# A change to a kernel

A Trainium2 kernel in raw Bass. Each change is traced through the code before it is run; then its result is given, and at the end why.

## The inputs

From the reference program:

~~~python
kernel_name = 'mk_vit_tower_postln_d2_tok_img256_r4_d77a67'
~~~

The reference program's inputs, by name, type and shape:

~~~text
x: float32 [8, 1, 1024, 64]
L0_tok_d_gamma_batched: float32 [1024, 1024]
L0_tok_Wq: float32 [64, 64]
L0_tok_bq: float32 [64]
L0_tok_Wk: float32 [64, 64]
L0_tok_bk: float32 [64]
L0_tok_Wv: float32 [64, 64]
L0_tok_bv: float32 [64]
L0_tok_Wo: float32 [64, 64]
L0_tok_bo: float32 [64]
L0_tok_prelu_a: float32 []
L0_attn_in_proj_w: float32 [256, 64]
L0_attn_conv_w: float32 [128, 1, 4]
L0_attn_conv_b: float32 [128]
L0_attn_sel_w: float32 [48, 128]
L0_attn_dt_w: float32 [128, 16]
L0_attn_dt_b: float32 [128]
L0_attn_A: float32 [128, 16]
L0_attn_D_param: float32 [128]
L0_attn_out_w: float32 [64, 128]
L0_ffn_gate_w: float32 [64, 16]
L0_ffn_gate_b: float32 [16]
L0_ffn_w1: float32 [16, 64, 128]
L0_ffn_w2: float32 [16, 64, 128]
L0_ffn_w3: float32 [16, 128, 64]
L1_attn_w_qkv: float32 [192, 64]
L1_attn_w_proj: float32 [64, 64]
L1_attn_b_proj: float32 [64]
L1_attn_rel_bias: float32 [127]
L1_ffn_route_id: int32 [64]
L1_ffn_Wi: float32 [128, 64]
L1_ffn_bi: float32 [128]
L1_ffn_Wr: float32 [2, 16, 128, 128]
L1_ffn_br: float32 [2, 16, 128]
L1_ffn_Ws: float32 [2, 1, 128, 128]
L1_ffn_bs: float32 [2, 1, 128]
L1_ffn_Wo: float32 [64, 128]
L1_ffn_bo: float32 [64]
~~~

## The kernel

This version passes the check below. Parts that the changes do not touch are left out, as marked.

~~~python
from contextlib import ExitStack
import numpy as np
import concourse.bass as bass
from concourse import mybir
F32 = mybir.dt.float32
BF16 = mybir.dt.bfloat16
I32 = mybir.dt.int32
ALU = mybir.AluOpType
ACT = mybir.ActivationFunctionType
AX = mybir.AxisListType
P = 128
B, T, D = 8, 1024, 64
PAIRS = B // 2
NT = T // P
CH = 512
NC = T // CH
NCH = 256
NN = T // NCH
E = 128
NS = 16
NX = 16
HID = 128
WS, H, HD = 64, 8, 8
NW = T // WS
LAYERS = 2
EPS = 1e-5
SUM_STEPS = 6
WCOL = HID + 1
# ... lines 29 to 37 stand in the diff
    gated=4 * NX, summed=4 * (NX - 1),
    q_zero=2, aq_ps=NC, ak_ps=NC, av_ps=2, q_blocks=2 * NC, k_blocks=H, k_blocks_late=H, v_blocks=4, att_ps=NW, biased=NW, row_max=NW,
    shifted=NW, att_exp=NW, probT_ps=NW, probT_sb=NW, pv_ps=NW, normed=NW, outT_ps=NW // 2, outT_sb=NW // 2,
# ... lines 41 to 44 left out
def build_tower(nc, i, out):
    with ExitStack() as ctx:
        def sb(name, shape, dt=F32):
            return ctx.enter_context(nc.sbuf_tensor(name, shape, dt))
        sem = {n: ctx.enter_context(nc.semaphore(n)) for n in PER}
        loaded = ctx.enter_context(nc.semaphore("loaded"))
        zeroed = ctx.enter_context(nc.semaphore("zeroed"))
        fold_ps = ctx.enter_context(nc.semaphore("fold_ps"))
        fold_sb = ctx.enter_context(nc.semaphore("fold_sb"))
        mix_loaded = ctx.enter_context(nc.semaphore("mix_loaded"))
        decay_loaded = [ctx.enter_context(nc.semaphore(f"decay_loaded{s}")) for s in range(NT)]
        table_loaded = ctx.enter_context(nc.semaphore("table_loaded"))
# ... lines 57 to 62 stand in the diff
        dve_chain = ctx.enter_context(nc.semaphore("dve_chain"))
        act_chain = ctx.enter_context(nc.semaphore("act_chain"))
        pair_done = ctx.enter_context(nc.semaphore("pair_done"))
        decayT = sb("decayT", [P, NT, T])
        wq_bd = sb("wq_bd", [P, P])
        wk_bd = sb("wk_bd", [P, P])
        wvo_bd = sb("wvo_bd", [P, P])
        wvT = sb("wvT", [D, D])
# ... lines 71 to 77 stand in the diff
        w_dt = sb("w_dt", [P, E])
        gate_bd = sb("gate_bd", [P, 2 * NX])
        w_a = sb("w_a", [P, 2, NX, HID], BF16)
# ... lines 81 to 95 left out
        ident = consts[:, 0:P]
        centre = consts[:, P:2 * P]
        average = consts[:, 2 * P:3 * P]
        head_mask = consts[:, 3 * P:3 * P + H]
        order = consts[:, 3 * P + H:3 * P + H + NX]
        VEC = {n: k for k, n in enumerate(i["vec_names"])}
# ... lines 102 to 110 stand in the diff
        h = [even, odd, even, odd, even]
# ... lines 112 to 118 stand in the diff
        dt = steps[:, 0:2 * T].rearrange("p (g t) -> p g t", g=2)
        u = steps[:, 2 * T:4 * T].rearrange("p (g t) -> p g t", g=2)
# ... lines 121 to 130 stand in the diff
        x_b = xc[:, 1, :].bitcast(BF16).rearrange("p (g t) -> p g t", g=2)
        x_part = zs[:, 0, :].bitcast(BF16).rearrange("p (k t) -> p k t", k=2)
        x_left = zs[:, 1, :]
# ... lines 134 to 146 left out
        ps = ctx.enter_context(nc.psum_tensor("ps", [P, 8, CH], F32))
        def banks(k, n=2):
            return ps[:, k:k + n, :].rearrange("p a b -> p (a b)")
# ... lines 150 to 167 left out
        def c_slot(k):
            return scratch[:, 4 + k % 2]
        def hs_slot(k):
            return scratch[:, 6 + k % 3]
        def hc_slot(k):
            return scratch[:, 9 + k % 3]
        def gated_out(k):
            return scratch[:, 6 + k % 2, 0:4 * D].rearrange("p (a b) -> p a b", a=4)
        def ffn_in(l, g):
            return scratch[:, 2 * l + g]
        RES_BANK = (0, 0, 6, 4)
# ... lines 179 to 184 left out
        def at(pair, name, n):
            return pair * PER[name] + n
# ... lines 187 to 191 left out
        def _(sp):
            sp.wait_ge(zeroed, 1)
            for dst, src in [(wq_bd[0:D, 0:D], i["wq"]), (wq_bd[D:P, D:P], i["wq"]),
# ... lines 195 to 197 left out
                             (sel_dt[:, :], i["sel_dt"]), (dt_wT[:, :], i["dt_wT"]), (consts[:, :], i["consts"])]:
                sp.dma_start(dst, src).then_inc(mix_loaded, 16)
            sp.dma_start(xT[:, :], i["x_first"]).then_inc(sem["x_loaded"], 16)
# ... lines 201 to 207 stand in the diff
                (aq_bd[0:D, 0:D], i["aqT"]), (aq_bd[D:P, D:P], i["aqT"]),
                (ak_bd[0:D, 0:D], i["akT"]), (ak_bd[D:P, D:P], i["akT"]),
# ... lines 210 to 214 left out
            sp.dma_start(table_dram, table).then_inc(sem["stored"], 16)
            def move(pair, more):
                sp.wait_ge(sem["h_ready"], at(pair, "h_ready", NN))
                sp.wait_ge(sem["stored"], 16)
                if more:
                    sp.dma_start(xT[:, :], i["x_next"][:, bass.ts(pair, T)]).then_inc(sem["x_loaded"], 16)
# ... lines 221 to 228 left out
                sp.dma_start(out[:, bass.ts(pair, T)], h[4][:, :]).then_inc(sem["stored"], 16)
# ... lines 230 to 232 left out
            sp.wait_ge(sem["stored"], 16 * (PAIRS + 1))
        @block.gpsimd
        def _(pool):
            pool.memset(wq_bd[:, :], 0.0)
            pool.memset(wk_bd[:, :], 0.0)
            pool.memset(gate_bd[:, :], 0.0)
            pool.memset(aq_bd[:, :], 0.0)
# ... lines 240 to 250 stand in the diff
                pool.tensor_tensor(wsT[:, l, :], wsT[:, l, :], ident, ALU.add).then_inc(shared_ready, 1)
            pool.wait_ge(mix_loaded, 16 * MIX_LOADS)
            pool.wait_ge(shared_ready, LAYERS)
            for l in range(LAYERS):
                t = table[:, l, :, 0:HID]
                pool.tensor_tensor(t, t, wsT[:, l, :].unsqueeze(1).to_broadcast([P, NX, HID]), ALU.add)
# ... lines 257 to 262 stand in the diff
            for k in range(1, SUM_STEPS):
                half //= 2
                pool.wait_ge(out_centred, k)
                pool.tensor_tensor(out_sum[:, :, 0:half], out_sum[:, :, 0:half], out_sum[:, :, half:2 * half],
                                   ALU.add).then_inc(out_centred, 1)
# ... lines 268 to 271 left out
            pool.tensor_tensor(to_model[:, :, :], to_model[:, :, :],
                               out_sum[:, :, 0:1].to_broadcast([P, NX + 4, D]),
                               ALU.subtract).then_inc(out_centred, 1)
            pool.wait_ge(table_ready, LAYERS)
            pool.wait_ge(w12_loaded, 16 * 4)
            for m in range(2):
                w = w12[m].rearrange("p a b -> p (a b)").rearrange("p (e c) -> p e c", e=NX)
                left = scratch[:, 10:12].rearrange("p a b -> p (a b)").rearrange("p (e c) -> p e c", e=NX)
                pool.tensor_scalar(w_a[:, m], w, 1.0, 1.0, ALU.mult, ALU.mult).then_inc(w12_split, 1)
                pool.wait_ge(w12_split, 5 * m + 1)
                pool.tensor_tensor(left, w, w_a[:, m], ALU.subtract).then_inc(w12_split, 1)
                pool.wait_ge(w12_split, 5 * m + 2)
                pool.tensor_scalar(w_b[:, m], left, 1.0, 1.0, ALU.mult, ALU.mult).then_inc(w12_split, 1)
                pool.wait_ge(w12_split, 5 * m + 3)
                pool.tensor_tensor(w_c[0][0:D, m], left[0:D], w_b[0:D, m], ALU.subtract)
                pool.tensor_scalar(w_c[1][0:D, m], w_a[0:D, m], 1.0, 1.0, ALU.mult, ALU.mult).then_inc(w12_split, 1)
                pool.wait_ge(w12_split, 5 * m + 4)
                pool.tensor_tensor(w_c[1][D:P, m], left[D:P], w_b[D:P, m], ALU.subtract)
# ... lines 290 to 295 stand in the diff
                        pool.wait_ge(sem["scanned"], at(pair, "scanned", k + 1))
                        pool.wait_ge(sem["c_sb"], at(pair, "c_sb", k + 1))
                        if k >= 3:
                            pool.wait_ge(sem["y_summed"], at(pair, "y_summed", k - 2))
                        pool.tensor_tensor(hc_slot(k), hs_slot(k), c_slot(k),
                                           ALU.mult).then_inc(sem["hc_ready"], 1)
                own, other = slice(D, P), slice(0, D)
# ... lines 303 to 309 left out
                for k in range(4, 4 * NX):
# ... lines 311 to 315 left out
                    pool.tensor_tensor(a, a, gated_out(k), ALU.add).then_inc(sem["summed"], 1)
                for w in range(NW):
# ... lines 318 to 320 left out
                    pool.tensor_tensor(
# ... lines 322 to 324 left out
                        ALU.subtract).then_inc(sem["shifted"], 1)
        @block.tensor
        def _(pe):
# ... lines 328 to 332 left out
            pe.matmul(ps[:, 2, 0:E], sel_dt[:, :], dt_wT[:, :], start=True, stop=True).then_inc(fold_ps, 1)
            pe.wait_ge(fold_sb, 1)
            with pe.Fori(0, PAIRS) as pair:
                mm = pe.matmul
# ... lines 337 to 342 left out
                for c in range(NC):
                    mm(ps[:, c, :], wq_bd[:, :], xT[:, c * CH:(c + 1) * CH], start=True, stop=True)\
                        .then_inc(sem["q_ps"], 1)
                pe.wait_ge(pair_done, pair + 1)
                for c in range(NC):
                    mm(ps[:, 2 + c, :], wk_bd[:, :], xT[:, c * CH:(c + 1) * CH], start=True, stop=True)\
                        .then_inc(sem["k_ps"], 1)
                for t in range(NT):
                    m = mm(ps[:, 6 + t // 4, (t % 4) * P:(t % 4 + 1) * P], xT[:, t * P:(t + 1) * P], wvo_bd[:, :],
                           start=True, stop=True)
                    if t % 4 == 3:
                        m.then_inc(sem["vw_ps"], 1)
                def scores(k):
                    g, s = divmod(k, NT)
                    half = slice(D * g, D * g + D)
                    pe.wait_ge(sem["qk_sb"], at(pair, "qk_sb", 2 * NC))
                    if k >= 2:
                        pe.wait_ge(sem["masked"], at(pair, "masked", k - 1))
                    for c in range(NC):
                        m = mm(ps[:, 2 * (k % 2) + c, :], qk[half, 1, s * P:(s + 1) * P],
                               qk[half, 0, c * CH:(c + 1) * CH], start=True, stop=True)
                    m.then_inc(sem["scores"], 1)
# ... lines 365 to 415 stand in the diff
                        m = mm(ps[:, 2 * (k % 2) + c, :], pick[:, n:n + 1].to_broadcast([P, P]),
                               bc[:, g, c * CH:(c + 1) * CH], start=True, stop=True)
# ... lines 418 to 423 stand in the diff
                        m = mm(ps[:, 4 + c, :], pick[:, NS + n:NS + n + 1].to_broadcast([P, P]),
                               bc[:, g, c * CH:(c + 1) * CH], start=True, stop=True)
                    m.then_inc(sem["c_ps"], 1)
                def sum_states(k):
# ... lines 428 to 434 stand in the diff
                        m = mm(ps[:, 6 + c, :], ident, hc_slot(k)[:, c * CH:(c + 1) * CH],
                               start=(n == 0), stop=(n == NS - 1))
# ... lines 437 to 439 left out
                for k in range(2 * NS + LAG):
# ... lines 441 to 444 left out
                    if k == 2 * NS + LAG - 1:
                        pe.wait_ge(sem["dbu_ready"], at(pair, "dbu_ready", 2 * NS))
# ... lines 447 to 464 left out
                def hidden(k):
# ... lines 466 to 471 left out
                    cols = slice(c * CH, (c + 1) * CH)
# ... lines 473 to 477 left out
                pe.wait_ge(w12_split, 10)
# ... lines 479 to 493 left out
                pe.wait_ge(sem["summed"], at(pair, "summed", 4 * (NX - 1)))
                for t in range(NT):
                    m = mm(ps[:, t // 4, (t % 4) * P:(t % 4 + 1) * P],
                           acc[:, t, :, :].rearrange("p a b -> p (a b)"), ident, start=False, stop=True,
                           skip_group_check=True)
# ... lines 499 to 517 left out
                def att_scores(w):
                    c = w // (NW // NC)
                    pe.wait_ge(sem["q_blocks"], at(pair, "q_blocks", 2 * NC if w else 2))
# ... lines 521 to 549 left out
                def att_proj(m_):
                    pe.wait_ge(sem["outT_sb"], at(pair, "outT_sb", m_ + 1))
                    for ww in range(2):
                        col = (2 * m_ + ww) * WS
                        for g in range(2):
                            m = mm(ps[D * g:D * g + D, 6 + col // CH, col % CH:col % CH + WS], projT[:, ww, :],
                                   att_outT(m_)[:, g * WS:(g + 1) * WS], start=False, stop=True,
                                   skip_group_check=True)
# ... lines 558 to 599 left out
        def _(act):
# ... lines 601 to 612 left out
            act.activation(w_dt[:, :], ps[:, 2, 0:E], ACT.Copy).then_inc(fold_sb, 1)
            with act.Fori(0, PAIRS) as pair:
                count[0] = 0
                def then(ins):
                    link(act, act_chain, per, pair, count, ins)
                def norm(k):
                    for c in range(NN):
# ... lines 620 to 622 left out
                        act.activation(sq[:, c * NCH:(c + 1) * NCH], norm_chunk(RES_BANK[k], c), ACT.Square,
                                       bias=res_bias(k) if k >= 2 else 0.0).then_inc(sem["squared"], 1)
                    for c in range(NN):
                        cols = slice(c * NCH, (c + 1) * NCH)
                        act.wait_ge(sem["var_ps"], at(pair, "var_ps", NN * k + c + 1))
                        then(act.activation(rs[:, cols], ps[:, VAR_BANKS[k][c], 0:NCH], ACT.Ln, bias=v("eps")))
                        act.activation(rs[:, cols], rs[:, cols], ACT.Exp, scale=-0.5).then_inc(sem["rstd"], 1)
                for c in range(NC):
                    act.wait_ge(sem["q_ps"], at(pair, "q_ps", c + 1))
                    act.activation(qk[:, 0, c * CH:(c + 1) * CH], ps[:, c, :], ACT.Identity, bias=v("bq"))\
                       .then_inc(sem["qk_sb"], 1)
                for c in range(NC):
# ... lines 635 to 666 stand in the diff
                        act.wait_ge(sem["hc_ready"], at(pair, "hc_ready", k - 1))
                    act.activation(c_slot(k), banks(4), ACT.Copy).then_inc(sem["c_sb"], 1)
                norm(0)
                act.wait_ge(sem["top_diff"], at(pair, "top_diff", 1))
                act.activation(g2[:, :], g2[:, :], ACT.Exp).then_inc(sem["top_exp"], 1)
                for k in range(4 * NX):
# ... lines 673 to 675 left out
                    act.activation(scratch[:, k % 2, 0:CH], ps[:, k % 2, :], ACT.Silu).then_inc(sem["silu_ready"], 1)
# ... lines 677 to 679 left out
                for hh in range(H):
                    act.activation(kb[:, 0:NW // 2, hh, :], ps[:, 2, :].rearrange("p (a b) -> p a b", b=WS), ACT.Copy,
                                   scale=head_mask[:, hh:hh + 1]).then_inc(sem["k_blocks"], 1)
                for c in range(NC):
                    act.wait_ge(sem["aq_ps"], at(pair, "aq_ps", c + 1))
                    for g in range(2):
                        half = slice(D * g, D * g + D)
                        act.activation(qb[half, NW // 2 * c:NW // 2 * (c + 1), D * g:D * g + WS],
                                       ps[half, c, :].rearrange("p (a b) -> p a b", b=WS), ACT.Copy,
                                       scale=float(HD) ** -0.5).then_inc(sem["q_blocks"], 1)
                for s in range(NW + 4):
                    if s < NW:
# ... lines 692 to 694 left out
                        act.activation(att_prob(s), att_shift(s), ACT.Exp).then_inc(sem["att_exp"], 1)
                    if 0 <= s - 1 < NW:
# ... lines 697 to 700 left out
                        act.activation(att_probT(w), ps[:, 2 + w % 2, :], ACT.Copy).then_inc(sem["probT_sb"], 1)
# ... lines 702 to 709 left out
                for g in range(2):
                    act.wait_ge(sem["f_in_ps"], at(pair, "f_in_ps", g + 1))
                    act.activation(ffn_in(0, g), banks(2 * g), ACT.Relu, bias=v("bi")).then_inc(sem["f0_ready"], 1)
# ... lines 713 to 722 left out
        def _(dve):
            dve.wait_ge(padded, 1)
# ... lines 725 to 728 left out
            with dve.Fori(0, PAIRS) as pair:
                count, per = [0], DVE_CHAIN
                def then(ins):
                    link(dve, dve_chain, per, pair, count, ins)
                def norm(k):
                    for c in range(NN):
                        cols = slice(c * NCH, (c + 1) * NCH)
                        r = norm_chunk(RES_BANK[k], c)
                        dve.wait_ge(sem["rstd"], at(pair, "rstd", NN * k + c + 1))
                        if k >= 2:
                            dve.scalar_tensor_tensor(out=h[k + 1][:, cols], in0=r, scalar=res_bias(k), in1=rs[:, cols],
                                                     op0=ALU.add, op1=ALU.mult).then_inc(sem["h_ready"], 1)
# ... lines 741 to 743 left out
                        if k == 0:
# ... lines 745 to 747 left out
                            dve.tensor_copy(x_part[:, 1, cols], x_left[:, cols]).then_inc(sem["x_low"], 1)
                for c in range(2):
                    dve.wait_ge(sem["vw_ps"], at(pair, "vw_ps", c + 1))
# ... lines 751 to 808 stand in the diff
                for k in range(2 * NS):
                    g, n = divmod(k, NS)
# ... lines 811 to 813 left out
                    dve.wait_ge(sem["dbu_ready"], at(pair, "dbu_ready", k + 1))
                    if k >= 3:
                        dve.wait_ge(sem["hc_ready"], at(pair, "hc_ready", k - 2))
                    dve.tensor_tensor_scan(hs_slot(k), dA_slot(k), dbu_slot(k), 0.0,
                                           ALU.mult, ALU.add).then_inc(sem["scanned"], 1)
# ... lines 819 to 828 stand in the diff
                dve.tensor_copy(x_a[0:D, 0, :], x_part[0:D, 0, :])
                dve.tensor_copy(x_b[0:D, 0, :], x_part[0:D, 0, :])
# ... lines 831 to 862 left out
                def gate(k):
# ... lines 864 to 868 left out
                    dve.tensor_tensor(gated_out(k) if e else acc[:, 4 * c:4 * c + 4, g, :],
                                      ps[:, 4 + k % 2, 0:4 * D].rearrange("p (a b) -> p a b", a=4),
                                      gates_v[:, 4 * c:4 * c + 4, g, e:e + 1].to_broadcast([P, 4, D]),
                                      ALU.mult).then_inc(sem["gated"], 1)
                for k in range(4 * NX):
# ... lines 874 to 876 left out
                    dve.tensor_tensor(scratch[:, 3 + k % 3, 0:CH], scratch[:, k % 2, 0:CH], ps[:, 2 + k % 2, :],
                                      ALU.mult).then_inc(sem["hidden"], 1)
# ... lines 879 to 881 left out
                for g in range(2):
                    dve.wait_ge(sem["gated"], at(pair, "gated", 4 * NX))
# ... lines 884 to 886 left out
                for hh in range(H):
                    dve.tensor_scalar(kb[:, NW // 2:NW, hh, :], ps[:, 3, :].rearrange("p (a b) -> p a b", b=WS),
                                      head_mask[:, hh:hh + 1], None, ALU.mult).then_inc(sem["k_blocks_late"], 1)
                dve.wait_ge(sem["av_ps"], at(pair, "av_ps", 2))
                av = banks(4).rearrange("p (w g hp d) -> p w g hp d", w=NW, g=2, hp=H // 2)
                for a in range(2):
                    half = slice(D * a, D * a + D)
                    for g in range(2):
                        dve.tensor_copy(vb[half, :, :, g, a, 0:HD], av[half, :, g, :, :]).then_inc(sem["v_blocks"], 1)
                def att_norm(m_):
# ... lines 897 to 900 left out
                    for g in range(2):
                        half = slice(D * g, D * g + D)
# ... lines 903 to 905 left out
                    for g in range(2):
                        half = slice(D * g, D * g + D)
# ... lines 908 to 931 left out
                    m.then_inc(sem["l0_second" if l == 0 else "l1_second"], 1)
                norm(3)
# ... lines 934 to 942 stand in the diff
    import concourse.bacc as _bacc
    from concourse import mybir as _mybir
# ... lines 945 to 947 left out
    def col(x):
        x = x.reshape(-1)
# ... lines 950 to 956 stand in the diff
    )
    names, columns = [], []
    for n, x in vecs.items():
        names += [n] + [f"{n}_{k}" for k in range(1, x.shape[1])]
# ... lines 961 to 967 stand in the diff
    head = (part[:, None] % D // HD == _np.arange(H)[None, :]).astype(f32)
    consts = _np.concatenate([
        _np.eye(P, dtype=f32), _np.eye(P, dtype=f32) - same / D, same / D, head,
        _np.broadcast_to(NX - _np.arange(NX, dtype=f32), (P, NX))], axis=1)
# ... lines 972 to 977 stand in the diff
    br = a["L1_ffn_br"].transpose(2, 0, 1)[..., None]
    xT = a["x"].reshape(2, PAIRS, T, D).transpose(0, 3, 1, 2).reshape(P, PAIRS * T)
    arrays = dict(
        x_first=xT[:, 0:T], x_next=xT[:, T:],
# ... lines 982 to 988 stand in the diff
        aqT=qkv[0:D].T, akT=qkv[D:2 * D].T, avT=qkv[2 * D:3 * D].T, projT=a["L1_attn_w_proj"].T,
        fiT=a["L1_ffn_Wi"].T, foT=a["L1_ffn_Wo"].T, wsT=a["L1_ffn_Ws"].reshape(LAYERS, HID, HID).transpose(2, 0, 1),
# ... lines 991 to 995 left out
    for name, x in arrays.items():
        x = _np.ascontiguousarray(x)
        maps[f"in_{name}"] = x
        ins[name] = nc.dram_tensor(f"in_{name}", x.shape, _mybir.dt.from_np(x.dtype), kind="ExternalInput").ap()
# ... lines 1000 to 1005 left out
~~~

## The check

Each version is built for the chip and then run in the instruction-level simulator with its race detector on. The run must end, and the outputs must be finite and agree with the reference within bounds. A version can fail by a data race, a semaphore race, a deadlock, NaN or inf, wrong values, a read of memory that it has not written, or a refusal by the build. The simulator fills memory that was never written with NaN and refuses most reads of bytes that still belong to an earlier tile.

## Change 1, to the kernel above

~~~diff
--- before.py
+++ after.py
@@ -29,9 +29,9 @@
 PER = dict(
     x_loaded=16, w_routed=16 * LAYERS * 2 * NT, stored=16,
     q_ps=NC, k_ps=NC, vw_ps=2, qk_sb=2 * NC, vw_sb=2, scores=2 * NT, masked=2 * NT, retained=2 * NT,
-    y_ready=2, yT_ps=2, h0_ready=2,
-    xin_ps=2, xin_sb=2, z_ps=2, z_ready=2, conv_ready=2, xc_ready=2, sel_ps=2, dt_ps=2, sel_hi=2, sel_split=2,
-    dt_neg=2, dt_ln=2, dt_ready=2, u_ready=2,
+    y_pos=2 * NC, y_neg=2 * NC, h0_ready=2 * NC, taps_ready=4,
+    xin_ps=2, z_ps=2, z_ready=2, xc_ready=2, sel_ps=2, dt_ps=2, sel_hi=2, sel_split=2,
+    dt_read=2, dt_ln=2, dt_ready=1, dt_late=1, u_ready=1, u_late=1,
     b_ps=2 * NS, c_ps=2 * NS, dA_ready=2 * NS, c_sb=2 * NS, dbu_ready=2 * NS, scanned=2 * NS, hc_ready=2 * NS,
     y_summed=2 * NS, y_read=2, gated_y=2,
     logit_ps=1, x_low=NN, x_split=1, x_split_g1=1, top_diff=1, top_exp=1, hh_ps=4 * NX, silu_ready=4 * NX, hidden=4 * NX, expert_ps=4 * NX,
@@ -57,6 +57,7 @@
         w12_loaded = ctx.enter_context(nc.semaphore("w12_loaded"))
         w12_split = ctx.enter_context(nc.semaphore("w12_split"))
         padded = ctx.enter_context(nc.semaphore("padded"))
+        conv_folded = ctx.enter_context(nc.semaphore("conv_folded"))
         out_centred = ctx.enter_context(nc.semaphore("out_centred"))
         shared_ready = ctx.enter_context(nc.semaphore("shared_ready"))
         table_ready = ctx.enter_context(nc.semaphore("table_ready"))
@@ -71,7 +72,8 @@
         wo_tok = sb("wo_tok", [D, D])
         vec = sb("vec", [P, i["vec"].shape[1]])
         rows = sb("rows", [P, i["rows"].shape[1]])
-        in_proj = sb("in_proj", [P, 2, 2 * E])
+        in_z = sb("in_z", [P, 2, E])
+        in_x = sb("in_x", [P, 2, 2, E])
         selT = sb("selT", [P, P])
         sel_dt = sb("sel_dt", [NS, E])
         dt_wT = sb("dt_wT", [NS, E])
@@ -102,9 +104,8 @@
         def v(name, k=0):
             return vec[:, VEC[name] + k:VEC[name] + k + 1]
         vo_row = sb("vo_row", [P, P])
-        bo_row = rows[:, 0:D]
-        gate_row = rows[:, D:D + NX]
-        rel_row = rows[:, D + NX:D + NX + WS]
+        gate_row = rows[:, 0:NX]
+        rel_row = rows[:, NX:NX + WS]
         bc = sb("bc", [P, 2, T], BF16)
         xT = bc[:, :, :].bitcast(F32).rearrange("p a b -> p (a b)")
         even, odd = sb("h_even", [P, T]), sb("h_odd", [P, T])
@@ -112,7 +113,7 @@
         work = sb("work", [P, 4 * T + 32])
         sq, rs = [work[:, k * T:(k + 1) * T] for k in (1, 2)]
         y_tok = work[:, 3 * T:4 * T].rearrange("p (t g d) -> p t g d", t=NT, g=2)
-        xpad = sb("xpad", [P, 2, T + 3])
+        taps = sb("taps", [P, 2, T + 3])
         xc = sb("xc", [P, 2, T])
         zs = sb("zs", [P, 2, T])
         steps = sb("steps", [P, LAYERS * 2 * NT * WCOL])
@@ -121,10 +122,11 @@
         scratch = sb("scratch", [P, 12, T])
         qk = dt
         vw = xc[:, 0, :].rearrange("p (a b) -> p a b", a=NT)
-        y_neg = zs[:, 0, :].rearrange("p (t g d) -> p t g d", t=NT, g=2)
+        y_pos, y_neg = zs[:, 0, :], zs[:, 1, :]
         w_ring = steps[:, :].rearrange("p (l g t c) -> p l g t c", l=LAYERS, g=2, t=NT)
         table = work[:, 0:LAYERS * NX * WCOL].rearrange("p (l e c) -> p l e c", l=LAYERS, e=NX)
         wsT = scratch[:, 6, 0:LAYERS * HID].rearrange("p (l c) -> p l c", l=LAYERS)
+        in_src = scratch[:, 10, 0:E]
         out_sum = scratch[:, 7, 0:(NX + 4) * D // 2].rearrange("p (a b) -> p a b", a=NX + 4)
         w12 = [u, scratch[:, 8:10]]
         x_a = xc[:, 0, :].bitcast(BF16).rearrange("p (g t) -> p g t", g=2)
@@ -201,7 +203,7 @@
             for s in range(NT):
                 sp.dma_start(decayT[:, s, :], i["decayT"][:, s, :]).then_inc(decay_loaded[s], 16)
             for dst, src in [
-                (in_proj[0:D, 0, :], i["in_projT"]), (in_proj[D:P, 1, :], i["in_projT"]), (selT[:, :], i["selT"]),
+                (in_src[0:D, :], i["in_xT"]), (in_src[D:P, :], i["in_xT"]), (in_x[:, :, :, :], i["taps"]), (in_z[0:D, 0, :], i["in_zT"]), (in_z[D:P, 1, :], i["in_zT"]), (selT[:, :], i["selT"]),
                 (pick[:, :], i["pick"]), (out_wT, i["out_wT"]), (w3, i["w3"]),
                 (foT, i["foT"]), (fiT[0:D, 0, :], i["fiT"]), (fiT[D:P, 1, :], i["fiT"]),
                 (gate_bd[0:D, 0:NX], i["gate_w"]), (gate_bd[D:P, NX:2 * NX], i["gate_w"]),
@@ -240,11 +242,11 @@
             pool.memset(ak_bd[:, :], 0.0)
             pool.memset(av_bd[:, :], 0.0)
             pool.memset(projT, 0.0)
-            pool.memset(in_proj[:, :, :], 0.0)
+            pool.memset(in_z[:, :, :], 0.0)
             pool.memset(fiT[:, :, :], 0.0)
             pool.memset(wvo_bd[:, :], 0.0).then_inc(zeroed, 1)
             pool.memset(vb[:, :, :, :, :, :], 0.0)
-            pool.memset(xpad[:, :, :], 0.0).then_inc(padded, 1)
+            pool.memset(taps[:, :, :], 0.0).then_inc(padded, 1)
             pool.wait_ge(table_loaded, 16 * 2)
             pool.wait_ge(mix_loaded, 16 * MIX_LOADS)
             for l in range(LAYERS):
@@ -257,6 +259,9 @@
                 t = table[:, l, :, HID]
                 pool.tensor_scalar(t, t, v("bs", l), None, ALU.add).then_inc(table_ready, 1)
             pool.wait_ge(loaded, 16 * LOADS)
+            pool.tensor_tensor(in_x[:, :, :, :].rearrange("p a b e -> p (a b) e"),
+                               in_x[:, :, :, :].rearrange("p a b e -> p (a b) e"),
+                               in_src[:, :].unsqueeze(1).to_broadcast([P, 4, E]), ALU.mult).then_inc(conv_folded, 1)
             half = D // 2
             pool.tensor_tensor(out_sum, to_model[:, :, 0:half], to_model[:, :, half:D],
                                ALU.add).then_inc(out_centred, 1)
@@ -290,6 +295,11 @@
                 pool.tensor_scalar(w_c[0][D:P, m], w_a[D:P, m], 1.0, 1.0, ALU.mult, ALU.mult).then_inc(w12_split, 1)
                 pool.wait_ge(w12_split, 5 * m + 5)
             with pool.Fori(0, PAIRS) as pair:
+                pool.wait_ge(sem["dt_ln"], at(pair, "dt_ln", 2))
+                pool.tensor_tensor(dt[:, 1, :], scratch[:, 5], scratch[:, 3], ALU.add).then_inc(sem["dt_late"], 1)
+                pool.wait_ge(sem["dt_late"], at(pair, "dt_late", 1))
+                pool.wait_ge(w12_split, 10)
+                pool.tensor_tensor(u[:, 1, :], dt[:, 1, :], xc[:, 1, :], ALU.mult).then_inc(sem["u_late"], 1)
                 for g in range(2):
                     for n in range(NS):
                         k = g * NS + n
@@ -365,51 +375,46 @@
                 scores(0)
                 for k in range(2 * NT):
                     g, s = divmod(k, NT)
+                    half = slice(D * g, D * g + D)
                     if k + 1 < 2 * NT:
                         scores(k + 1)
                     pe.wait_ge(sem["masked"], at(pair, "masked", k + 1))
                     pe.wait_ge(sem["vw_sb"], at(pair, "vw_sb", 2))
-                    for t in range(NT):
-                        m = mm(ps[:, 4 + g, t * D:(t + 1) * D], scratch[:, k % 4, t * P:(t + 1) * P],
-                               vw[:, s, D * g:D * g + D], start=(s == 0 and t == 0), stop=(s == NT - 1),
-                               skip_group_check=True)
-                    m.then_inc(sem["retained"], 1)
-                for t in range(NT):
-                    pe.wait_ge(sem["y_ready"], at(pair, "y_ready", 2))
-                    m = pe.transpose(ps[:, 6 + t // 4, (t % 4) * P:(t % 4 + 1) * P],
-                                     y_tok[:, t, :, :].rearrange("p a b -> p (a b)"), ident)
-                    if t % 4 == 3:
-                        m.then_inc(sem["yT_ps"], 1)
+                    for c in range(NC):
+                        m = mm(ps[half, 4 + c, :], vw[:, s, half], scratch[:, k % 4, c * CH:(c + 1) * CH],
+                               start=(s == 0), stop=(s == NT - 1))
+                        m.then_inc(sem["retained"], 1)
                 pe.wait_ge(loaded, 16 * LOADS)
-                for g in range(2):
-                    pe.wait_ge(sem["h0_ready"], at(pair, "h0_ready", 2))
-                    if g:
-                        pe.wait_ge(sem["xin_sb"], at(pair, "xin_sb", 1))
-                    for c in range(NC):
-                        m = mm(ps[:, c, :], in_proj[:, g, 0:E], h[0][:, c * CH:(c + 1) * CH], start=True, stop=True)
+                pe.wait_ge(conv_folded, 1)
+                for g in range(2):
+                    pe.wait_ge(sem["taps_ready"], at(pair, "taps_ready", 2 * g + 2))
+                    for c in range(NC):
+                        for lag in range(2):
+                            m = mm(ps[:, 2 * g + c, :], in_x[:, g, lag, :],
+                                   taps[:, g, c * CH + 3 - 2 * lag:c * CH + 3 - 2 * lag + CH],
+                                   start=(lag == 0), stop=(lag == 1))
                     m.then_inc(sem["xin_ps"], 1)
-                    if g:
-                        pe.wait_ge(sem["z_ready"], at(pair, "z_ready", 1))
-                    for c in range(NC):
-                        m = mm(ps[:, 2 + c, :], in_proj[:, g, E:2 * E], h[0][:, c * CH:(c + 1) * CH],
+                for g in range(2):
+                    pe.wait_ge(sem["h0_ready"], at(pair, "h0_ready", 2 * NC))
+                    for c in range(NC):
+                        m = mm(ps[:, 4 + 2 * g + c, :], in_z[:, g, :], h[0][:, c * CH:(c + 1) * CH],
                                start=True, stop=True)
                     m.then_inc(sem["z_ps"], 1)
                 for g in range(2):
-                    pe.wait_ge(sem["xc_ready"], at(pair, "xc_ready", g + 1))
+                    pe.wait_ge(sem["xc_ready"], at(pair, "xc_ready", 2))
                     if g:
-                        pe.wait_ge(sem["sel_split"], at(pair, "sel_split", 1))
-                    for c in range(NC):
-                        m = mm(ps[:, 4 + c, :], selT[:, :], xc[:, g, c * CH:(c + 1) * CH], start=True, stop=True)
+                        pe.wait_ge(sem["z_ready"], at(pair, "z_ready", 2))
+                    for c in range(NC):
+                        m = mm(ps[:, 4 * g + c, :], selT[:, :], xc[:, g, c * CH:(c + 1) * CH], start=True, stop=True)
                     m.then_inc(sem["sel_ps"], 1)
-                    if g:
-                        pe.wait_ge(sem["dt_neg"], at(pair, "dt_neg", 1))
-                    for c in range(NC):
-                        m = mm(ps[:, 6 + c, :], w_dt[:, :], xc[:, g, c * CH:(c + 1) * CH], start=True, stop=True)
+                    for c in range(NC):
+                        m = mm(ps[:, 4 * g + 2 + c, :], w_dt[:, :], xc[:, g, c * CH:(c + 1) * CH],
+                               start=True, stop=True)
                     m.then_inc(sem["dt_ps"], 1)
                 def spread_b(k):
                     g, n = divmod(k, NS)
-                    pe.wait_ge(sem["sel_split"], at(pair, "sel_split", 2))
-                    pe.wait_ge(sem["z_ready"], at(pair, "z_ready", 2))
+                    pe.wait_ge(sem["sel_split"], at(pair, "sel_split", 1 + g))
+                    pe.wait_ge(sem["dt_read"], at(pair, "dt_read", 1))
                     if k >= 2:
                         pe.wait_ge(sem["dbu_ready"], at(pair, "dbu_ready", k - 1))
                     for c in range(NC):
@@ -418,6 +423,8 @@
                     m.then_inc(sem["b_ps"], 1)
                 def spread_c(k):
                     g, n = divmod(k, NS)
+                    if k == 0:
+                        pe.wait_ge(sem["sel_split"], at(pair, "sel_split", 2))
                     if k:
                         pe.wait_ge(sem["c_sb"], at(pair, "c_sb", k))
                     for c in range(NC):
@@ -428,7 +435,7 @@
                     g, n = divmod(k, NS)
                     pe.wait_ge(sem["hc_ready"], at(pair, "hc_ready", k + 1))
                     if n == 0:
-                        pe.wait_ge(sem["dt_neg"], at(pair, "dt_neg", 2))
+                        pe.wait_ge(sem["dt_read"], at(pair, "dt_read", 2))
                         if g:
                             pe.wait_ge(sem["y_read"], at(pair, "y_read", 1))
                     for c in range(NC):
@@ -635,32 +642,36 @@
                     act.wait_ge(sem["k_ps"], at(pair, "k_ps", c + 1))
                     act.activation(qk[:, 1, c * CH:(c + 1) * CH], ps[:, 2 + c, :], ACT.Identity, bias=v("bk"))\
                        .then_inc(sem["qk_sb"], 1)
-                for c in range(NC):
-                    act.wait_ge(sem["yT_ps"], at(pair, "yT_ps", c + 1))
-                    act.wait_ge(sem["stored"], at(pair, "stored", 16))
-                    act.activation(h[0][:, c * CH:(c + 1) * CH], ps[:, 6 + c, :], ACT.Copy)\
-                       .then_inc(sem["h0_ready"], 1)
+                for g in range(2):
+                    half = slice(D * g, D * g + D)
+                    for c in range(NC):
+                        act.wait_ge(sem["retained"], at(pair, "retained", NC * ((g + 1) * NT - 1) + c + 1))
+                        act.activation(y_pos[half, c * CH:(c + 1) * CH], ps[half, 4 + c, :], ACT.Relu,
+                                       bias=v("bo_tok")[half]).then_inc(sem["y_pos"], 1)
                 for g in range(2):
                     act.wait_ge(sem["xin_ps"], at(pair, "xin_ps", g + 1))
-                    act.activation(xpad[:, g, 3:3 + T], banks(0), ACT.Copy).then_inc(sem["xin_sb"], 1)
+                    act.activation(xc[:, g, :], banks(2 * g), ACT.Silu, bias=v("conv_b")).then_inc(sem["xc_ready"], 1)
+                for g in range(2):
                     act.wait_ge(sem["z_ps"], at(pair, "z_ps", g + 1))
-                    act.activation(zs[:, g, :], banks(2), ACT.Silu).then_inc(sem["z_ready"], 1)
-                for g in range(2):
-                    act.wait_ge(sem["conv_ready"], at(pair, "conv_ready", g + 1))
-                    act.activation(xc[:, g, :], scratch[:, g], ACT.Silu, bias=v("conv_b")).then_inc(sem["xc_ready"], 1)
+                    act.activation(zs[:, g, :], banks(4 + 2 * g), ACT.Silu).then_inc(sem["z_ready"], 1)
+                act.preload_act_table_set("natural_log_exp_and_others")
                 for g in range(2):
                     act.wait_ge(sem["sel_ps"], at(pair, "sel_ps", g + 1))
-                    act.activation(bc[:, g, :], banks(4), ACT.Copy).then_inc(sem["sel_hi"], 1)
-                act.preload_act_table_set("natural_log_exp_and_others")
-                for g in range(2):
-                    act.wait_ge(sem["dt_neg"], at(pair, "dt_neg", g + 1))
-                    then(act.activation(scratch[:, 2 + g], scratch[:, 2 + g], ACT.Exp))
+                    act.activation(bc[:, g, :], banks(4 * g), ACT.Copy).then_inc(sem["sel_hi"], 1)
+                    act.wait_ge(sem["dt_ps"], at(pair, "dt_ps", g + 1))
+                    act.activation(scratch[:, 4 + g], banks(4 * g + 2), ACT.Relu, bias=v("dt_b"))
+                    m = act.activation(scratch[:, 2 + g], banks(4 * g + 2), ACT.Abs, bias=v("dt_b"))
+                    m.then_inc(sem["dt_read"], 1)
+                    act.wait_ge(sem["dt_read"], at(pair, "dt_read", g + 1))
+                    then(act.activation(scratch[:, 2 + g], scratch[:, 2 + g], ACT.Exp, scale=-1.0))
                     act.activation(scratch[:, 2 + g], scratch[:, 2 + g], ACT.Ln, bias=v("one")).then_inc(sem["dt_ln"], 1)
-                act.wait_ge(sem["u_ready"], at(pair, "u_ready", 2))
+                act.wait_ge(sem["u_ready"], at(pair, "u_ready", 1))
                 for k in range(2 * NS):
                     g, n = divmod(k, NS)
                     if k >= 2:
                         act.wait_ge(sem["scanned"], at(pair, "scanned", k - 1))
+                    if k == NS:
+                        act.wait_ge(sem["dt_late"], at(pair, "dt_late", 1))
                     act.activation(dA_slot(k), dt[:, g, :], ACT.Exp, scale=v("A", n)).then_inc(sem["dA_ready"], 1)
                     act.wait_ge(sem["c_ps"], at(pair, "c_ps", k + 1))
                     if k >= 2:
@@ -751,58 +762,54 @@
                     dve.tensor_tensor(vw[:, 4 * c:4 * c + 4, :], ps[:, 6 + c, :].rearrange("p (a b) -> p a b", a=4),
                                       vo_row[:, :].unsqueeze(1).to_broadcast([P, 4, P]), ALU.add)\
                        .then_inc(sem["vw_sb"], 1)
+                def shrink(g):
+                    half = slice(D * g, D * g + D)
+                    for c in range(NC):
+                        cols = slice(c * CH, (c + 1) * CH)
+                        dve.wait_ge(sem["y_pos"], at(pair, "y_pos", NC * g + c + 1))
+                        dve.tensor_scalar(y_neg[half, cols], ps[half, 4 + c, :], v("bo_tok")[half], 0.0,
+                                          ALU.add, ALU.min).then_inc(sem["y_neg"], 1)
+                        dve.wait_ge(sem["y_neg"], at(pair, "y_neg", NC * g + c + 1))
+                        if g == 0 and c == 0:
+                            dve.wait_ge(sem["stored"], at(pair, "stored", 16))
+                        dve.scalar_tensor_tensor(out=h[0][half, cols], in0=y_neg[half, cols], scalar=v("prelu")[half],
+                                                 in1=y_pos[half, cols], op0=ALU.mult, op1=ALU.add)\
+                           .then_inc(sem["h0_ready"], 1)
                 for k in range(2 * NT):
                     dve.wait_ge(decay_loaded[k % NT], 16)
                     dve.wait_ge(sem["scores"], at(pair, "scores", k + 1))
+                    if k == NT + 2:
+                        shrink(0)
                     if k >= 4:
-                        dve.wait_ge(sem["retained"], at(pair, "retained", k - 3))
+                        dve.wait_ge(sem["retained"], at(pair, "retained", NC * (k - 3)))
                     dve.tensor_tensor(scratch[:, k % 4], banks(2 * (k % 2)), decayT[:, k % NT, :], ALU.mult)\
                        .then_inc(sem["masked"], 1)
-                dve.wait_ge(sem["stored"], 16)
-                for g in range(2):
-                    dve.wait_ge(sem["retained"], at(pair, "retained", (g + 1) * NT))
-                    y = y_tok[:, :, g, :]
-                    yn = y_neg[:, :, g, :]
-                    then(dve.tensor_tensor(y, ps[:, 4 + g, :].rearrange("p (a b) -> p a b", a=NT),
-                                           bo_row.unsqueeze(1).to_broadcast([P, NT, D]), ALU.add))
-                    then(dve.tensor_scalar(yn, y, 0.0, v("prelu"), ALU.min, ALU.mult))
-                    dve.scalar_tensor_tensor(out=y, in0=y, scalar=0.0, in1=yn, op0=ALU.max, op1=ALU.add)\
-                       .then_inc(sem["y_ready"], 1)
-                for g in range(2):
-                    dve.wait_ge(sem["xin_sb"], at(pair, "xin_sb", g + 1))
-                    cv = scratch[:, g]
-                    then(dve.tensor_scalar(cv, xpad[:, g, 0:T], v("conv_w", 0), None, ALU.mult))
-                    for k in range(1, 4):
-                        m = dve.scalar_tensor_tensor(out=cv, in0=xpad[:, g, k:k + T], scalar=v("conv_w", k), in1=cv,
-                                                     op0=ALU.mult, op1=ALU.add)
-                        if k < 3:
-                            then(m)
-                    m.then_inc(sem["conv_ready"], 1)
+                shrink(1)
+                for g in range(2):
+                    own, other = slice(D * g, D * g + D), slice(D * (1 - g), D * (1 - g) + D)
+                    dve.wait_ge(sem["h0_ready"], at(pair, "h0_ready", NC * (g + 1)))
+                    dve.tensor_copy(taps[own, g, 3:3 + T], h[0][own, :]).then_inc(sem["taps_ready"], 1)
+                    dve.tensor_copy(taps[other, g, 4:3 + T], h[0][own, 0:T - 1]).then_inc(sem["taps_ready"], 1)
                 for g in range(2):
                     dve.wait_ge(out_centred, SUM_STEPS + 2)
                     dve.wait_ge(sem["sel_hi"], at(pair, "sel_hi", g + 1))
                     left = scratch[:, 6 + g]
-                    then(dve.tensor_tensor(left[D:P], banks(4)[D:P], bc[D:P, g, :], ALU.subtract))
+                    then(dve.tensor_tensor(left[D:P], banks(4 * g)[D:P], bc[D:P, g, :], ALU.subtract))
                     then(dve.tensor_copy(bc[D:P, g, :], left[D:P]))
                     dve.tensor_tensor(bc[96:P, g, :], left[96:P], bc[96:P, g, :], ALU.subtract)\
                        .then_inc(sem["sel_split"], 1)
-                    dve.wait_ge(sem["dt_ps"], at(pair, "dt_ps", g + 1))
-                    arg = scratch[:, 4 + g]
-                    then(dve.tensor_scalar(arg, banks(6), v("dt_b"), None, ALU.add))
-                    dve.scalar_tensor_tensor(out=scratch[:, 2 + g], in0=arg, scalar=-1.0, in1=arg,
-                                             op0=ALU.mult, op1=ALU.min).then_inc(sem["dt_neg"], 1)
-                for g in range(2):
-                    dve.wait_ge(sem["dt_ln"], at(pair, "dt_ln", g + 1))
-                    dve.scalar_tensor_tensor(out=dt[:, g, :], in0=scratch[:, 4 + g], scalar=0.0, in1=scratch[:, 2 + g],
-                                             op0=ALU.max, op1=ALU.add).then_inc(sem["dt_ready"], 1)
-                    dve.wait_ge(sem["dt_ready"], at(pair, "dt_ready", g + 1))
-                    dve.wait_ge(w12_split, 10)
-                    dve.tensor_tensor(u[:, g, :], dt[:, g, :], xc[:, g, :], ALU.mult).then_inc(sem["u_ready"], 1)
-                dve.wait_ge(sem["u_ready"], at(pair, "u_ready", 2))
+                dve.wait_ge(sem["dt_ln"], at(pair, "dt_ln", 1))
+                dve.tensor_tensor(dt[:, 0, :], scratch[:, 4], scratch[:, 2], ALU.add).then_inc(sem["dt_ready"], 1)
+                dve.wait_ge(sem["dt_ready"], at(pair, "dt_ready", 1))
+                dve.wait_ge(w12_split, 10)
+                dve.tensor_tensor(u[:, 0, :], dt[:, 0, :], xc[:, 0, :], ALU.mult).then_inc(sem["u_ready"], 1)
+                dve.wait_ge(sem["u_ready"], at(pair, "u_ready", 1))
                 def drive(k):
                     dve.wait_ge(sem["b_ps"], at(pair, "b_ps", k + 1))
                     if k >= 2:
                         dve.wait_ge(sem["scanned"], at(pair, "scanned", k - 1))
+                    if k == NS:
+                        dve.wait_ge(sem["u_late"], at(pair, "u_late", 1))
                     dve.tensor_tensor(dbu_slot(k), u[:, k // NS, :], banks(2 * (k % 2)), ALU.mult)\
                        .then_inc(sem["dbu_ready"], 1)
                 drive(0)
@@ -819,10 +826,10 @@
                     if k in (NS + 1, 2 * NS - 1):
                         gg = k // (2 * NS - 1)
                         dve.wait_ge(sem["y_summed"], at(pair, "y_summed", (gg + 1) * NS))
-                        dve.scalar_tensor_tensor(out=xpad[:, gg, 3:3 + T], in0=xc[:, gg, :], scalar=v("D"),
+                        dve.scalar_tensor_tensor(out=u[:, gg, :], in0=xc[:, gg, :], scalar=v("D"),
                                                  in1=banks(6), op0=ALU.mult, op1=ALU.add).then_inc(sem["y_read"], 1)
                         dve.wait_ge(sem["y_read"], at(pair, "y_read", gg + 1))
-                        dve.tensor_tensor(u[:, gg, :], xpad[:, gg, 3:3 + T], zs[:, gg, :], ALU.mult)\
+                        dve.tensor_tensor(u[:, gg, :], u[:, gg, :], zs[:, gg, :], ALU.mult)\
                            .then_inc(sem["gated_y"], 1)
                 norm(0)
                 dve.wait_ge(sem["x_low"], at(pair, "x_low", NN))
@@ -934,9 +941,9 @@
                 dve.memset(m1[:, :], 0.0).then_inc(pair_done, 1)
                 assert count[0] == per, count[0]
 MIX_LOADS = 11
-LOADS = 20
+LOADS = 23
 ACT_CHAIN = 18
-DVE_CHAIN = 51
+DVE_CHAIN = 39
 def kernel(**a):
     import ml_dtypes
     import numpy as _np
@@ -950,7 +957,7 @@
         return _np.concatenate([x] * (P // x.size)).reshape(P, 1)
     vecs = dict(
         bq=col(a["L0_tok_bq"]), bk=col(a["L0_tok_bk"]), bv=col(a["L0_tok_bv"]),
-        prelu=_np.broadcast_to(a["L0_tok_prelu_a"], (P, 1)), conv_w=a["L0_attn_conv_w"].reshape(E, 4),
+        prelu=_np.broadcast_to(a["L0_tok_prelu_a"], (P, 1)), bo_tok=col(a["L0_tok_bo"]),
         conv_b=col(a["L0_attn_conv_b"]), dt_b=col(a["L0_attn_dt_b"]), A=a["L0_attn_A"], D=col(a["L0_attn_D_param"]),
         b_proj=col(a["L1_attn_b_proj"]), bo=col(a["L1_ffn_bo"]), bi=col(a["L1_ffn_bi"]),
         bs=a["L1_ffn_bs"].reshape(LAYERS, HID).T, eps=_np.full((P, 1), EPS, f32), one=_np.ones((P, 1), f32),
@@ -961,7 +968,7 @@
         columns.append(x)
     windows = _np.lib.stride_tricks.sliding_window_view(a["L1_attn_rel_bias"], WS)[::-1]
     rows = _np.concatenate([
-        _np.broadcast_to(a["L0_tok_bo"], (P, D)), _np.broadcast_to(a["L0_ffn_gate_b"], (P, NX)),
+        _np.broadcast_to(a["L0_ffn_gate_b"], (P, NX)),
         _np.concatenate([windows, windows])], axis=1)
     part = _np.arange(P)
     same = (part[:, None] // D == part[None, :] // D).astype(f32)
@@ -972,6 +979,13 @@
     pick = _np.zeros((P, 2 * NS), ml_dtypes.bfloat16)
     for q in (0, 2, 3):
         pick[32 * q + _np.arange(2 * NS), _np.arange(2 * NS)] = 1
+    in_projT = a["L0_attn_in_proj_w"].T
+    conv_w = a["L0_attn_conv_w"].reshape(E, 4)
+    taps = _np.empty((P, 2, 2, E), f32)
+    for g in range(2):
+        for lag in range(2):
+            taps[D * g:D * g + D, g, lag] = conv_w[:, 3 - 2 * lag]
+            taps[D * (1 - g):D * (1 - g) + D, g, lag] = conv_w[:, 2 - 2 * lag]
     sel = a["L0_attn_sel_w"]
     qkv = a["L1_attn_w_qkv"]
     wr = a["L1_ffn_Wr"].transpose(3, 0, 1, 2)
@@ -982,7 +996,8 @@
         decayT=a["L0_tok_d_gamma_batched"].T.reshape(NT, P, T).transpose(1, 0, 2),
         wq=a["L0_tok_Wq"], wk=a["L0_tok_Wk"], wvT=a["L0_tok_Wv"].T, wo_tok=a["L0_tok_Wo"],
         vec=_np.concatenate(columns, axis=1), rows=rows, consts=consts, pick=pick,
-        in_projT=a["L0_attn_in_proj_w"].T, selT=_np.concatenate([sel[NS:]] * 4).T, sel_dt=sel[:NS],
+        taps=taps, in_xT=in_projT[:, 0:E],
+        in_zT=in_projT[:, E:], selT=_np.concatenate([sel[NS:]] * 4).T, sel_dt=sel[:NS],
         dt_wT=a["L0_attn_dt_w"].T, out_wT=a["L0_attn_out_w"].T, gate_w=a["L0_ffn_gate_w"],
         w1=a["L0_ffn_w1"].transpose(1, 0, 2).reshape(D, 2, T), w2=a["L0_ffn_w2"].transpose(1, 0, 2).reshape(D, 2, T),
         w3=a["L0_ffn_w3"].transpose(1, 0, 2),
~~~

### Trace

1. Hunks in order.
- PER: removes `y_ready`, `yT_ps`, `xin_sb`, `conv_ready`, `dt_neg`. It adds `y_pos`, `y_neg`, `taps_ready`, `dt_read`, `dt_late`, `u_late`, and leaves `retained=2 * NT`.
- Semaphores: adds `conv_folded`.
- Buffers: `in_proj` becomes `in_z` and `in_x`; `bo_row` goes; `xpad` becomes `taps`; `y_pos, y_neg` take `zs`; `in_src` is `scratch[:, 10, 0:E]`.
- SP: new loads.
- Pool: new memsets, a fold multiply, and `dt[:, 1]` and `u[:, 1]` at the top of each pair.
- PE: retention writes feature-major into banks 4 and 5. The in-projection uses banks 0-3, z uses 4-7, and sel and dt use 0-3 and then 4-7. Waits in `spread_b`, `spread_c` and `sum_states` change.
- ACT: `y_pos`, Silu straight from PSUM, and Relu and Abs for the softplus.
- DVE: `shrink`, tap copies, half of the dt work, and y into `u`.
- Host: constants, `LOADS`, `DVE_CHAIN` and arrays.

2. Load count. The old list had two `in_proj` transfers. The new one has two for `in_src`, one for `in_x` and two for `in_z`, which is +3, and 20 + 3 = 23 matches `LOADS = 23`. The zeros of `in_z` precede `zeroed`, which SP awaits.

3. Chain count on DVE. The removed `then` calls are 2 per g in the token part (4), 3 per g in the convolution (6) and 1 per g for `arg` (2), 12 in all. 51 - 12 = 39 agrees. ACT keeps one `then` per g in the softplus, so 18 stands.

4. Convolution algebra. `taps[own, g, 3 + t]` holds h[t] and `taps[other, g, 4 + t]` holds h[t], so the other half at 3 + t is h[t-1]. Lag 0 starts at 3 and weighs these by `conv_w` 3 and 2. Lag 1 starts at 1, giving h[t-2] and h[t-3] with weights 1 and 0. Columns 0-2 (own) and 0-3 (other) stay zero from the Pool memset, and DVE waits on `padded`. The values are right, and the last read for c=1 ends at 3 + 1024, inside the row.

5. Retention in pair 0. For k=0 the output is `ps[0:64, 4 + c, :]`, with 64 stationary columns from `vw[:, s, half]`. For k=8 it is partitions 64-127 with `start` set. Does that start clear the g=0 group? The Trainium skill's PSUM page limits the zero region to the quadrants written, so the two halves are independent. ACT reading the low half while PE writes the high half is also in different quadrants.

6. Does `shrink(0)` at k=10 deadlock in pair 0? DVE waits for `y_pos` 1 and 2, and ACT waits for `retained` 2*7 + 1 = 15 and 16. These need k=7 on PE, hence `masked` 8, which was issued before. It does not deadlock.

7. Now the `retained` count itself. The increment `m.then_inc(sem["retained"], 1)` is indented inside `for c in range(NC)`, so it fires NC = 2 times per k, and 2 * 16 = 32 times per pair. The waits agree with that inside one pair: the last is 2*15 + 2 = 32, and DVE uses `NC * (k - 3)`. But `at` returns `pair * PER[name] + n`, and PER still says `retained=2 * NT` = 16.

8. Values by hand. Pair 0 ends at 32. In pair 1 ACT's first wait is 16 + 15 = 31, already met, and the following ones are 32, then 47 and 48 for g=1. So after `k_ps`, ACT may read `ps[0:64, 4, :]` before any or all of pair 1's retention matmuls into it. DVE at k=4 waits for 16 + 2 = 18, also met, and writes `scratch[:, 0]` while PE may still read it for k=0. Does another wait close this? DVE has waited for `scores` 5, but PE issues `scores(4)` before the k=3 retention and after that of k=2. Issue order there may cover slot 0, though it is not a completion wait. For ACT's read nothing printed stands between `k_ps` and the bank 4 read, so that one is open. An omitted assert over PER cannot be seen.

9. Pool's new block. It reads `scratch[:, 5]` and `scratch[:, 3]` after `dt_ln` 2. Who overwrites slot 5? `c_slot(1)` is `scratch[:, 4 + 1]`, written by ACT's Copy at k=1. ACT got there through `u_ready` 1 (DVE only, slots 4 and 2) and `c_ps` 2. The `hc_ready` wait applies only from k=2, and `dt_late` is awaited only at k == NS. PE's `spread_c(1)` waits for `c_sb` 1, and `spread_b` for `sel_split`, `dt_read` and `dbu_ready`. None comes from Pool. Thus ACT's write of slot 5 is unordered with Pool's read, already in pair 0. The `dbu_slot` definition is left out, so slot 3 stays unjudged.

10. PSUM hand-overs in the scan. `spread_b(0)` into banks 0,1 follows `sel_split` 1, after both ACT and DVE have read them. `spread_b(1)` into 2,3 follows `dt_read` 1, counted on Abs after Relu in ACT's strict FIFO. `spread_c(0)` waits for `sel_split` 2 and `sum_states` for `dt_read` 2. All four bank pairs are covered.

11. `u` as the y buffer. At k=17 DVE writes `u[:, 0]`; its drives 0-15 were completed by `dbu_ready` waits. At k=31 the last drive is covered by `dbu_ready` 32. `y_read` sits between the two steps.

12. `zs` reuse. Silu of z follows `z_ps`, which follows `h0_ready` 4, so every read of `y_pos` and `y_neg` has finished.

13. Weighing. Two ordering faults stand: Pool's read of `scratch[:, 5]` against ACT's `c_slot(1)` in pair 0, and from pair 1 the halved stride of `retained`, which frees ACT's read of bank 4 from the matmuls writing it. Wrong values would follow from the second, but the race detector should report an unordered access before outputs are compared. No wait becomes unreachable, because the thresholds are too low rather than too high. The forecast is a data race.

Verdict before the run: it fails with a data race (chance of passing: 3 in 100).

### Result

The version failed with a data race.

~~~text
RaceCondition: Single-core race (core 0)
WRITE(scratch) without proper synchronization with prior op READ(scratch) which is Pool instruction #47, but this WRITE is only synchronized with Pool instructions through #46.
Prior Instruction I-902 :  PL TensorTensor wait:S[dt_ln]>=R[Pool_tmp_899] out=[dt.float32@steps_set+1024:[[4128, 128], [1, 1024]]] in=[dt.float32@scratch_set+5120:[[12288, 128], [1, 1024]], dt.float32@scratch_set+3072:[[12288, 128], [1, 1024]]] op=AluOpType.add  update:S[dt_late]++1
Current Instruction I-4895 : DVE TensorTensor wait:S[b_ps]>=R[DVE_tmp_4892] out=[dt.float32@scratch_set+3072:[[12288, 128], [1, 1024]]] in=[dt.float32@steps_set+2048:[[4128, 128], [1, 1024]], dt.float32@ps_set+1024:[[4096, 128], [1, 1024]]] op=AluOpType.mult  update:S[dbu_ready]++1
~~~

## Trying a fix

Step 9 names Pool I-902's unawaited read. The message catches its slot 3, float offset 3072, which step 9 left unjudged, overwritten by DVE I-4895, likely `drive(1)`. Both `drive(1)` and ACT's `c_slot(1)` need `dt_late` 1. Steps 7 and 8 give the `retained` stride, mended too.

~~~diff
--- before.py
+++ after.py
@@ -29,5 +29,5 @@
 PER = dict(
     x_loaded=16, w_routed=16 * LAYERS * 2 * NT, stored=16,
-    q_ps=NC, k_ps=NC, vw_ps=2, qk_sb=2 * NC, vw_sb=2, scores=2 * NT, masked=2 * NT, retained=2 * NT,
+    q_ps=NC, k_ps=NC, vw_ps=2, qk_sb=2 * NC, vw_sb=2, scores=2 * NT, masked=2 * NT, retained=2 * NT * NC,
     y_pos=2 * NC, y_neg=2 * NC, h0_ready=2 * NC, taps_ready=4,
     xin_ps=2, z_ps=2, z_ready=2, xc_ready=2, sel_ps=2, dt_ps=2, sel_hi=2, sel_split=2,
@@ -671,5 +671,5 @@
                     if k >= 2:
                         act.wait_ge(sem["scanned"], at(pair, "scanned", k - 1))
-                    if k == NS:
+                    if k == 1:
                         act.wait_ge(sem["dt_late"], at(pair, "dt_late", 1))
                     act.activation(dA_slot(k), dt[:, g, :], ACT.Exp, scale=v("A", n)).then_inc(sem["dA_ready"], 1)
@@ -811,4 +811,6 @@
                     if k == NS:
                         dve.wait_ge(sem["u_late"], at(pair, "u_late", 1))
+                    if k == 1:
+                        dve.wait_ge(sem["dt_late"], at(pair, "dt_late", 1))
                     dve.tensor_tensor(dbu_slot(k), u[:, k // NS, :], banks(2 * (k % 2)), ALU.mult)\
                        .then_inc(sem["dbu_ready"], 1)
~~~

`dt_late` rises when Pool's add has read slots 3 and 5, so both overwriters now follow it. ACT's earlier wait still covers `dt[:, 1, :]` at k == NS. Pool needs only `dt_ln` 2 first, so no cycle arises. A `retained` stride of 32 matches the increments. The remaining risk is a left-out use of `retained`, or a further race in the many reused buffers. Chance of passing: 83 in 100.

The patched version passed the check.

The pass confirms that the two `dt_late` waits and the `retained` stride of 32, taken together, leave no reported race; neither was run alone, nor on a chip. The patch cures the fault and keeps the add on Pool. It gives up the overlap of that add with scan step 1 on ACT, and on DVE with `drive(1)` and the step 0 scan issued behind it. ACT's wait also holds the k=1 `dA_ready` activation, though `c_slot(1)` is the write that needs it. The message's operands, `u[:, 0]` and `banks(2)`, belong to a drive with odd k below 16. Its printed wait on `b_ps` fits `drive(1)`, since every later drive waits on `scanned` after `b_ps`.

## Why change 1 failed

The deciding rule, from the Trainium skill's architecture page, is that engines run in parallel and only semaphores order them. Before the change DVE itself read both halves' softplus slots and waited for `u_ready` 2 ahead of `drive(0)`, and ACT waited for `u_ready` 2 before the scan, so both overwriters followed the reads.

The second fault has its own rule: the stride that `at` multiplies by `pair` has to equal the increments of one pair. Before the change `retained` rose once per k, which matched `2 * NT`.

A chip could read overwritten values into `dt[:, 1]`; not run.

The trace in hindsight. Step 9 decided it: Pool's new add reads softplus slots that the scan reuses, with no wait on `dt_late` before k=16. It argued through slot 5, and that pair is open by the printed waits. The detector reported the same read against DVE in slot 3, which step 9 left unjudged because `dbu_slot` is not printed; the message settles that it lands there.

The second fault, steps 7 and 8, holds on recount: 32 increments per pair against a stride of 16, so pair 1 waits for 31 and 32 already met. ACT's read of bank 4 is an open pair of it. Step 8 left slot 0 in doubt, but the wait for `scores` 5 does cover it: matmuls complete in program order, and `scores(4)` is issued after the k=0 retention. The failing run stopped at the first fault and does not test it. The patched version mends both, so its pass does not show what the stride alone would have done.

To carry over. When work on one half moves to another engine, list every later reuse of the slots it reads and, for each engine that overwrites them, find a chain of waits, direct or through another engine, that puts its first write after the read. When an increment moves into an inner loop, recount the per-iteration stride as well as the waits.
